# A change to a kernel

A Trainium2 kernel in raw Bass. Each change is traced through the code before it is run; then its result is given, and at the end why.

## The inputs

The reference program's inputs, by name, type and shape:

~~~text
x: float32 [16, 64, 256]
ctx_2048: float32 [16, 64, 256]
g_xattn: float32 [1]
g_ffn: float32 [1]
L0_xattn_gamma: float32 []
L0_ffn_w_gate: float32 [1024, 256]
L0_ffn_w_up: float32 [1024, 256]
L0_ffn_w_down: float32 [256, 1024]
L0_ffn_ln_weight: float32 [1024]
~~~

## The kernel

This version passes the check below.

~~~python
import concourse.bass as bass
from concourse import mybir
from contextlib import ExitStack
F32 = mybir.dt.float32
BF16 = mybir.dt.bfloat16
ALU = mybir.AluOpType
ACT = mybir.ActivationFunctionType
AX = mybir.AxisListType
P = 128
UNITS, ROWS, COLS = 16, 64, 256
HEADS, DH = 8, 8
INNER = 1024
TILES = UNITS * ROWS // P
KC = COLS // P
IC = INNER // P
BUFS = 4
LN_EPS, CLIP_EPS, RMS_EPS = 1e-5, 1e-5, 1e-6
QMAX = 127.0
ROUND = 1.5 * 2.0 ** 23
SHIFT_ROW = 96
TWO_ONES = 1.0 + 0x3F80 / 2.0 ** 23
LEAD = 5
ITERS = UNITS // BUFS
DMA = 16
FREE = 2
FREE1 = 1
def high_half(ap):
    return ap.bitcast(BF16).rearrange("p (n two) -> p n two", two=2)[:, :, 1]
def build(nc, xh_d, kh_d, vt_d, xtok_d, gx_d, gf_d, gamma_d, wg_d, wu_d, wd_d, lnw_d, scr_q, scr_k, scr_o, scr_i, out_d):
    ctx = ExitStack()
    with ctx:
        def sb(name, shape, dt):
            return ctx.enter_context(nc.sbuf_tensor(name, shape, dt))
        def ps(name, shape, dt):
            return ctx.enter_context(nc.psum_tensor(name, shape, dt))
        def sem(name):
            return ctx.enter_context(nc.semaphore(name))
        FREE_N = HEADS * COLS
        HALF = FREE_N // 2
        qf = sb("qf", [P, FREE_N], F32)
        kf = sb("kf", [P, FREE_N], F32)
        rq = sb("rq", [P, FREE_N], F32)
        rk = sb("rk", [P, FREE_N], F32)
        qp = sb("qp", [P, 3, FREE_N], BF16)
        kp = sb("kp", [P, 3, FREE_N], BF16)
        qs = sb("qs", [P, BUFS, FREE_N], BF16)
        ks = sb("ks", [P, BUFS, FREE_N], BF16)
        zrow = sb("zrow", [2, FREE_N], BF16)
        vt = sb("vt", [P, KC, UNITS * ROWS], F32)
        vw = sb("vw", [P, 2, KC, HEADS, 32], F32)
        pr = sb("pr", [P, 8, KC, COLS], F32)
        mx = sb("mx", [P, 2, 2 * HEADS], F32)
        mp = sb("mp", [2 * HEADS, 2, P], BF16)
        osb = sb("osb", [P, 2, COLS], F32)
        num = sb("num", [P, TILES, COLS], F32)
        den = sb("den", [P, TILES, COLS // DH], F32)
        inv = sb("inv", [P, TILES, COLS // DH], F32)
        invt = sb("invt", [P, 2, COLS], F32)
        stats = sb("stats", [P, HEADS, 6], F32)
        mv = sb("mv", [P, HEADS, 2], F32)
        ve = sb("ve", [P, HEADS], F32)
        rs = sb("rs", [P, HEADS], F32)
        mhalf = sb("mhalf", [P, HEADS], F32)
        ident = sb("ident", [P, P], F32)
        identb = sb("identb", [P, P], BF16)
        ones = sb("ones", [P, P], F32)
        gates = sb("gates", [P, 3], F32)
        tg = sb("tg", [P, 2], F32)
        warm = sb("warm", [P, 1], F32)
        cx = sb("cx", [P, 1], F32)
        x1 = sb("x1", [P, TILES, COLS], F32)
        wf = sb("wf", [P, 3, 2 * INNER], F32)
        wt = sb("wt", [P, 3, 2 * INNER], BF16)
        wgt = wt[:, 0, :].rearrange("p (c n) -> p c n", c=KC)
        wut = wt[:, 1, :].rearrange("p (c n) -> p c n", c=KC)
        wdt = wt[:, 2, :].rearrange("p (c n) -> p c n", c=IC)
        wsum = sb("wsum", [P, 3], F32)
        wmean = sb("wmean", [P, 3], F32)
        winv = sb("winv", [P, 3], F32)
        lnw = sb("lnw", [P, INNER], F32)
        cd = sb("cd", [P, 1], F32)
        st2 = sb("st2", [P, TILES, 6], F32)
        mv2 = sb("mv2", [P, TILES, 2], F32)
        ve2 = sb("ve2", [P, TILES], F32)
        rs2 = sb("rs2", [P, TILES], F32)
        xn = kf[:, :].rearrange("p (t n) -> p t n", t=TILES)
        yr = qf[:, 0:INNER]
        z = rq[:, :].rearrange("p (r h n) -> p r h n", r=2, h=2)
        y = rk[:, :].rearrange("p (r n) -> p r n", r=2)
        xi = sb("xi", [P, TILES, COLS], BF16)
        am = sb("am", [P, TILES], F32)
        ams = sb("ams", [P, TILES], F32)
        asc = sb("asc", [P, TILES], F32)
        gsc = sb("gsc", [P, TILES], F32)
        usc = sb("usc", [P, TILES], F32)
        uri = sb("uri", [P, TILES], F32)
        eu2 = sb("eu2", [P, TILES], F32)
        xt = sb("xt", [P, KC, P], BF16)
        sg = sb("sg", [P, 2, 512], F32)
        sq = sb("sq", [P, INNER], BF16)
        yi = sb("yi", [P, INNER], BF16)
        ht = sb("ht", [P, IC, P], BF16)
        ss, ym, vh, fh, ah, rc, sh, osc = (
            sb(n, [P, 2], F32) for n in ("ss", "ym", "vh", "fh", "ah", "rc", "sh", "osc"))
        ot = sb("ot", [P, 2, COLS], F32)
        s2 = [ps(f"s2_{n}", [P, 2, 512], F32) for n in range(2)]
        mb = [ps(f"mb_{n}", [P, 512], F32) for n in range(2)]
        mtb = ps("mtb", [P, 512], F32)
        ob = ps("ob", [P, 2, COLS], F32)
        xtp = mb[0][:, 0:128].bitcast(BF16).rearrange("p (c n) -> p c n", c=KC)
        op_ = mb[1][:, 0:COLS]
        wsp = mtb[:, P:P + 3]
        htp = mtb[:, :].bitcast(BF16).rearrange("p (c n) -> p c n", c=IC)
        xh_in = [sem(f"xh_in{n}") for n in range(2)]
        kh_in = [sem(f"kh_in{n}") for n in range(2)]
        vt_in = sem("vt_in"); gate_in = sem("gate_in")
        xtok_in = sem("xtok_in"); lnw_in = sem("lnw_in")
        w_in = [sem(f"w_in{n}") for n in range(3)]
        pool_step = sem("pool_step"); q_clear = sem("q_clear"); k_clear = sem("k_clear")
        zero_set = sem("zero_set"); consts = sem("consts")
        stat = sem("stat"); mean_var = sem("mean_var"); var_eps = sem("var_eps"); rstd = sem("rstd")
        normed = sem("normed"); rq_done = sem("rq_done"); rk_done = sem("rk_done")
        q3_done = sem("q3_done"); k3_done = sem("k3_done")
        k1_cast = sem("k1_cast"); k2_cast = sem("k2_cast"); q1_cast = sem("q1_cast"); q2_cast = sem("q2_cast")
        parts_out = [sem(f"parts_out{n}") for n in range(2)]
        first_in = sem("first_in")
        stack_in = [sem(f"stack_in{n}") for n in range(BUFS)]
        shift_in = [sem(f"shift_in{n}") for n in range(BUFS)]
        max_scored = sem("max_scored"); max_taken = sem("max_taken")
        max_turned = sem("max_turned"); max_cast = sem("max_cast"); max_cut = sem("max_cut")
        scored = sem("scored"); exp_done = sem("exp_done"); v_filled = sem("v_filled")
        pv_done = sem("pv_done"); o_copied = sem("o_copied")
        sums_out = [sem(f"sums_out{n}") for n in range(2)]; osb_free = sem("osb_free")
        shipped = [sem(f"shipped{n}") for n in range(2)]
        den_inv = sem("den_inv"); den_gated = sem("den_gated")
        inv_out = [sem(f"inv_out{n}") for n in range(2)]; inv_in = [sem(f"inv_in{n}") for n in range(2)]
        att_done = sem("att_done"); finished = sem("finished")
        tanhed = sem("tanhed"); gated = sem("gated")
        w_abs = sem("w_abs"); w_summed = sem("w_summed"); w_stat = sem("w_stat"); w_rounded = sem("w_rounded"); w_cut = sem("w_cut")
        w_ready = sem("w_ready")
        a_stat = sem("a_stat"); a_mean = sem("a_mean"); a_var = sem("a_var"); a_rstd = sem("a_rstd")
        a_normed = sem("a_normed"); a_max = sem("a_max"); a_scale = sem("a_scale"); a_round = sem("a_round")
        scales = sem("scales"); x_int = sem("x_int")
        x_turned = sem("x_turned"); x_copied = sem("x_copied")
        gu_done = sem("gu_done"); silued = sem("silued"); z_done = sem("z_done"); squared = sem("squared")
        y_done = sem("y_done"); y_max = sem("y_max"); b_step = sem("b_step"); b_var = sem("b_var")
        b_rstd = sem("b_rstd"); y_scale = sem("y_scale"); y_scaled = sem("y_scaled"); y_int = sem("y_int")
        h_turned = sem("h_turned"); h_copied = sem("h_copied"); down_done = sem("down_done")
        o_ready = sem("o_ready"); o_out = [sem("o_out0"), sem("o_out1")]
        passed = [sem(f"passed{n}") for n in range(4)]
        block = ctx.enter_context(nc.Block())
        STACK0 = [2 * DMA] * BUFS
        SHIFT = 2 * DMA
        STACK = 3 * DMA
        @block.sync
        def _(sp):
            for par in range(2):
                sp.sem_inc(o_out[par], DMA)
            for h in range(2):
                half = slice(h * HALF, (h + 1) * HALF)
                sp.dma_start(qf[:, half], xh_d[:, half]).then_inc(xh_in[h], DMA)
                sp.dma_start(kf[:, half], kh_d[:, half]).then_inc(kh_in[h], DMA)
            for n, g in enumerate((gx_d, gf_d, gamma_d)):
                sp.dma_start(gates[:, n:n + 1], g.rearrange("(a n) -> a n", a=1).to_broadcast((P, 1))).then_inc(gate_in, DMA)
            def part_to_dram(scr, at, src, n, h):
                half = slice(h * HALF, (h + 1) * HALF)
                sp.dma_start(scr[:, at, :, half], src[:, n, half]).then_inc(parts_out[h], DMA)
            def parts_to_dram(which, h):
                for key, n, done in which:
                    sp.wait_ge(done, h + 1)
                    if key:
                        part_to_dram(scr_k, n, kp, n, h)
                        if n < 2:
                            part_to_dram(scr_k, n + 3, kp, n, h)
                    else:
                        part_to_dram(scr_q, n, qp, n, h)
            parts = [(True, 0, k1_cast), (True, 1, k2_cast), (True, 2, k3_done),
                     (False, 0, q1_cast), (False, 1, q2_cast), (False, 2, q3_done)]
            def load_stack(unit, k, lo, n_cols, arrived):
                src = scr_q[bass.ds(unit, 1), :, :, lo:lo + n_cols].rearrange("o n d c -> (o n d) c")
                sp.dma_start(qs[0:9 * DH, k, lo:lo + n_cols],
                             bass.AP(src.tensor, src.offset, [[0, 3], [FREE_N, 3 * DH], [1, n_cols]])).then_inc(arrived, DMA)
                src = scr_k[bass.ds(unit, 1), :, :, lo:lo + n_cols].rearrange("o n d c -> (o n d) c")
                sp.dma_start(ks[0:9 * DH, k, lo:lo + n_cols],
                             bass.AP(src.tensor, src.offset, [[DH * FREE_N, 3], [FREE_N, 3 * DH], [1, n_cols]])).then_inc(arrived, DMA)
            parts_to_dram(parts, 0)
            parts_to_dram(parts[:1], 1)
            sp.wait_ge(q_clear, 1)
            sp.wait_ge(k_clear, 1)
            sp.wait_ge(parts_out[0], 8 * DMA)
            load_stack(0, 0, 0, HALF, first_in)
            parts_to_dram(parts[1:], 1)
            sp.wait_ge(parts_out[1], 8 * DMA)
            load_stack(0, 0, HALF, HALF, stack_in[0])
            for unit in range(1, BUFS):
                load_stack(unit, unit, 0, FREE_N, stack_in[unit])
            sp.dma_start(vt[:, :, :], vt_d.rearrange("(c p) n -> p c n", p=P)).then_inc(vt_in, DMA)
            def next_stack(i, k):
                sp.wait_ge(scored, i * 16 + 4 * (k + 1))
                sp.sem_inc(passed[3], 1)
                sp.dma_start(qs[SHIFT_ROW:SHIFT_ROW + 2, k, :], zrow[:, :]).then_inc(stack_in[k], DMA)
                load_stack(i * BUFS + (k + BUFS), k, 0, FREE_N, stack_in[k])
            def shift_rows(i, k):
                buf = k % BUFS
                sp.wait_ge(max_cut, i * BUFS + (k + 1))
                for n in range(2):
                    row = qs[SHIFT_ROW + n:SHIFT_ROW + n + 1, buf, :].rearrange("o (h q) -> o h q", q=P)
                    sp.dma_start(row, mp[:, n, :]).then_inc(shift_in[buf], DMA)
            def load_weight(n, w_d, chunks):
                sp.dma_start(wf[:, n, :].rearrange("p (c n) -> p c n", c=chunks),
                             w_d.rearrange("(c p) n -> p c n", p=P)).then_inc(w_in[n], DMA)
            shift_rows(0, 0)
            load_weight(0, wg_d, KC)
            load_weight(1, wu_d, KC)
            shift_rows(0, 1)
            load_weight(2, wd_d, IC)
            def inv_to_dram(i, m):
                sp.wait_ge(den_gated, i * 2 + (m + 1))
                sp.sem_inc(passed[3], 1)
                sp.dma_start(scr_i[bass.ds(i * 2 + m, 1)].rearrange("o p n -> (o p) n"),
                             inv[:, bass.ds(i * 2 + m, 1), :].rearrange("p o n -> p (o n)")).then_inc(inv_out[m % 2], DMA)
            def inv_by_token(i, m):
                par = m % 2
                sp.wait_ge(att_done, i * 2 + (m - 1 + FREE))
                sp.sem_inc(passed[3], 1)
                sp.wait_ge(inv_out[par], i * DMA + (m // 2 + 1) * DMA)
                sp.sem_inc(passed[3], 1)
                src = scr_i[bass.ds(i * 2 + m, 1)].rearrange("o p n -> (o p) n")
                src = bass.AP(src.tensor, src.offset, [[COLS, 2 * HEADS], [0, DH], [1, COLS]])
                sp.dma_start(invt[:, par, :], src).then_inc(inv_in[par], DMA)
            def turn(i, k, first, last):
                if not last:
                    next_stack(i, k)
                if k == 3 and not first:
                    inv_to_dram(i, -1)
                if not last or k + 2 < BUFS:
                    shift_rows(i, k + 2)
                if k == 0 and not first:
                    inv_to_dram(i, -2)
                if k == 1 and not first:
                    inv_by_token(i, -2)
                if k == 3 and not first:
                    inv_by_token(i, -1)
            for k in range(BUFS):
                turn(0, k, True, False)
                if k == 1:
                    sp.dma_start(x1[:, :, :], xtok_d.rearrange("(t p) n -> p t n", p=P)).then_inc(xtok_in, DMA)
                    sp.dma_start(lnw[:, :], lnw_d.rearrange("(a n) -> a n", a=1).to_broadcast((P, INNER))).then_inc(lnw_in, DMA)
            with sp.Fori(1, ITERS - 1) as i:
                for k in range(BUFS):
                    turn(i, k, False, False)
            for k in range(BUFS):
                turn(ITERS - 1, k, False, True)
            for m in range(2):
                inv_to_dram(ITERS - 1, m)
                inv_by_token(ITERS - 1, m)
            out_v = out_d.rearrange("(t p) n -> t p n", p=P)
            with sp.Fori(0, TILES // 2) as i:
                for par in range(2):
                    sp.wait_ge(o_ready, i * 2 + (par + 1 + FREE1))
                    sp.sem_inc(passed[3], 1)
                    sp.dma_start(out_v[bass.ds(i * 2 + par, 1)].rearrange("o p n -> (o p) n"), ot[:, par, :]).then_inc(o_out[par], DMA)
            for par in range(2):
                sp.wait_ge(o_out[par], (TILES // 2 + 1) * DMA)
        @block.gpsimd
        def _(pool):
            pool.sem_inc(att_done, FREE)
            steps = [0]
            def step(ins):
                steps[0] += 1
                ins.then_inc(pool_step, 1)
                pool.wait_ge(pool_step, steps[0])
            step(nc.gpsimd.memset(mhalf[:, :], -0.5))
            nc.gpsimd.memset(ks[64:P, :, :].bitcast(F32), 0.0).then_inc(k_clear, 1)
            pool.wait_ge(k_clear, 1)
            for h in range(2):
                pool.wait_ge(var_eps, h + 1)
                nc.gpsimd.tensor_tensor(rs[:, 4 * h:4 * h + 4], ve[:, 4 * h:4 * h + 4], mhalf[:, 0:4], ALU.pow).then_inc(rstd, 1)
                half = slice(h * HALF, (h + 1) * HALF)
                pool.wait_ge(rk_done, h + 1)
                nc.gpsimd.tensor_tensor(kp[:, 2, half], rk[:, half], high_half(rk[:, half]), ALU.subtract).then_inc(k3_done, 1)
            step(nc.gpsimd.memset(zrow[:, :].bitcast(F32), 0.0))
            nc.gpsimd.memset(ks[SHIFT_ROW:SHIFT_ROW + 2, :, :].bitcast(F32), TWO_ONES).then_inc(consts, 1)
            pool.wait_ge(consts, 1)
            step(nc.gpsimd.memset(ones[:, :], 1.0))
            for m in (ident, identb):
                step(nc.gpsimd.memset(m[:, :], 0.0))
                nc.gpsimd.affine_select(out=m[:, :], in_=m[:, :], compare_op=ALU.not_equal, fill=1.0,
                                        base=0, pattern=[[-1, P]], channel_multiplier=1).then_inc(consts, 1)
            step(nc.gpsimd.memset(vw[:, :, :, :, :], 0.0))
            for buf in range(2):
                for a in range(2):
                    step(nc.gpsimd.memset(vw[:, buf, :, 4 * a:4 * a + 4, 16 * a + 8:16 * a + 16], 1.0))
            pool.wait_ge(vt_in, DMA)
            def fill_values(unit, buf):
                for c in range(KC):
                    for a in range(2):
                        dst = vw[:, buf, c, 4 * a:4 * a + 4, 16 * a:16 * a + 8]
                        src = vt[:, c, bass.ds(unit * ROWS, ROWS)].rearrange("p (g a d) -> p g a d", a=2, d=DH)[:, :, a, :]
                        nc.gpsimd.tensor_copy(dst, src).then_inc(v_filled, 1)
            for unit in range(2):
                fill_values(unit, unit)
            def send(i, k):
                pool.wait_ge(o_copied, i * BUFS + (k + 1 + FREE1))
                pool.sem_inc(passed[0], 1)
                pool.dma_start(scr_o[bass.ds(i * BUFS + k, 1)].rearrange("o p n -> (o p) n"), osb[:, k % 2, :]).then_inc(sums_out[k % 2], DMA)
            def fetch(i, k):
                r, tile, unit = k % 2, i * 2 + k // 2, i * BUFS + k
                pool.wait_ge(sums_out[r], i * 2 * DMA + (k // 2 + 1) * DMA)
                pool.sem_inc(osb_free, 1)
                base = scr_o[bass.ds(unit, 1)].rearrange("o p n -> (o p) n")
                pool.dma_start(num[ROWS * r:ROWS * (r + 1), bass.ds(tile, 1), :].rearrange("p o n -> p (o n)"),
                               bass.AP(base.tensor, base.offset, [[2 * DH * COLS, HEADS], [COLS, DH], [1, COLS]])).then_inc(shipped[r], DMA)
                base = scr_o[bass.ds(unit, 1), DH:DH + 1].rearrange("o p n -> (o p) n")
                pool.dma_start(den[ROWS * r:ROWS * (r + 1), bass.ds(tile, 1), :].rearrange("p o n -> p (o n)"),
                               bass.AP(base.tensor, base.offset, [[2 * DH * COLS, HEADS], [COLS // DH, DH], [1, COLS // DH]])).then_inc(shipped[r], DMA)
            def refill(i, k):
                pool.wait_ge(pv_done, i * 8 + (2 * (k + 1) + FREE))
                fill_values(i * BUFS + (k + 2), k % 2)
            def add_attention(i, m):
                tile, par = i * 2 + m, m % 2
                att = num[:, bass.ds(tile, 1), :].rearrange("p o n -> p (o n)")
                xin = x1[:, bass.ds(tile, 1), :].rearrange("p o n -> p (o n)")
                pool.wait_ge(inv_in[par], i * DMA + (m // 2 + 1) * DMA)
                pool.sem_inc(passed[0], 1)
                nc.gpsimd.tensor_tensor(att, att, invt[:, par, :], ALU.mult).then_inc(att_done, 1)
                pool.wait_ge(att_done, i * 2 + (m + 1 + FREE))
                pool.sem_inc(passed[0], 1)
                nc.gpsimd.tensor_tensor(xin, xin, att, ALU.add).then_inc(finished, 1)
            def rstd_x(n, t0, count):
                pool.wait_ge(a_var, n + 1)
                nc.gpsimd.tensor_tensor(rs2[:, t0:t0 + count], ve2[:, t0:t0 + count], mhalf[:, 0:count], ALU.pow).then_inc(a_rstd, 1)
            def turn(i, k, first, last):
                if not last or k + 2 < BUFS:
                    refill(i, k)
                send(i, k)
                if not (first and k == 0):
                    fetch(i, k - 1)
                if k >= 2 and not first:
                    add_attention(i, k - 4)
            for k in range(BUFS):
                turn(0, k, True, False)
            pool.wait_ge(xtok_in, DMA)
            with pool.Fori(1, ITERS - 1) as i:
                for k in range(BUFS):
                    turn(i, k, False, False)
            for k in range(BUFS):
                if k == 1:
                    rstd_x(0, 0, 4)
                turn(ITERS - 1, k, False, True)
            fetch(ITERS - 1, BUFS - 1)
            def rstd_h(t, par):
                pool.wait_ge(b_var, t + 1)
                nc.gpsimd.tensor_tensor(fh[:, par:par + 1], vh[:, par:par + 1], mhalf[:, 0:1], ALU.pow).then_inc(b_rstd, 1)
            def weigh(t, par, first):
                pool.wait_ge(z_done, t * 2 + 2)
                if not first:
                    pool.wait_ge(y_max, t - 1)
                nc.gpsimd.tensor_tensor(y[:, par, :], z[:, par, :, :].rearrange("p a n -> p (a n)"), lnw[:, :], ALU.mult).then_inc(y_done, 1)
            def scale_y(t, par, first):
                pool.wait_ge(y_scale, t + 1)
                if not first:
                    pool.wait_ge(y_int, t)
                pool.sem_inc(passed[0], 1)
                nc.gpsimd.tensor_scalar(yr, y[:, par, :], sh[:, par:par + 1], ROUND, ALU.mult, ALU.add).then_inc(y_scaled, 1)
                pool.wait_ge(y_scaled, t + 1)
            def period(t, m, lo, hi):
                par = m % 2
                if m - 1 >= lo and m - 1 < hi:
                    rstd_h(t + (m - 1), 1 - par)
                if m < hi:
                    weigh(t + m, par, lo == 0 and m < 2)
                if m - 1 >= lo and m - 1 < hi:
                    scale_y(t + (m - 1), 1 - par, lo == 0 and m - 1 < 1)
            pool.wait_ge(lnw_in, DMA)
            rstd_x(1, 4, 2)
            period(0, 0, 0, TILES)
            add_attention(ITERS, -2)
            period(0, 1, 0, TILES)
            add_attention(ITERS, -1)
            rstd_x(2, 6, 2)
            period(0, 2, 0, TILES)
            period(0, 3, 0, TILES)
            with pool.Fori(2, TILES // 2) as i:
                for m in range(2):
                    period(i * 2, m, -9, 99)
            period(0, TILES, 0, TILES)
        @block.scalar
        def _(act):
            act.sem_inc(exp_done, FREE)
            act.sem_inc(osb_free, FREE)
            act.sem_inc(o_copied, FREE1)
            def cast(dst, n, src, h, ready, at, done):
                half = slice(h * HALF, (h + 1) * HALF)
                act.wait_ge(ready, at)
                nc.scalar.activation(dst[:, n, half], high_half(src[:, half]), ACT.Copy).then_inc(done, 1)
            cast(kp, 0, kf, 0, kh_in[0], DMA, k1_cast)
            cast(kp, 0, kf, 1, kh_in[1], DMA, k1_cast)
            for h in range(2):
                cast(kp, 1, rk, h, rk_done, h + 1, k2_cast)
                cast(qp, 0, qf, h, normed, 4 * (h + 1), q1_cast)
                cast(qp, 1, rq, h, rq_done, h + 1, q2_cast)
            act.wait_ge(gate_in, 3 * DMA)
            nc.scalar.activation(tg[:, :], gates[:, 0:2], ACT.Tanh).then_inc(tanhed, 1)
            def exps(i, b):
                act.wait_ge(pv_done, i * 8 + (b + 1))
                for pair in range(2):
                    act.wait_ge(scored, i * 16 + (2 * b + pair + 1))
                    slot = 4 * (b % 2) + 2 * pair
                    nc.scalar.activation(pr[:, slot:slot + 2, :, :].rearrange("p h c n -> p h (c n)"), s2[pair][:, :, :],
                                         ACT.Exp, scale=float(DH) ** -0.5).then_inc(exp_done, 1)
            def copy_sums(i, k):
                r = k % 2
                act.wait_ge(osb_free, i * BUFS + (k + 1))
                act.wait_ge(pv_done, i * 8 + (2 * k + 2 + FREE))
                nc.scalar.activation(osb[:, r, :], ob[:, r, :], ACT.Copy).then_inc(o_copied, 1)
            def cast_maxima(i, k):
                first = isinstance(i, int) and i == 0 and k == 0
                act.wait_ge(max_turned, i * BUFS + (k + 1))
                if not first:
                    act.wait_ge(shift_in[(k - 1) % BUFS], i * SHIFT + ((k - 1) // BUFS + 1) * SHIFT)
                nc.scalar.activation(mp[:, 0, :], mtb[0:2 * HEADS, 0:P], ACT.Copy).then_inc(max_cast, 1)
            def sum_weight(n):
                act.wait_ge(w_in[n], DMA)
                nc.scalar.activation(wt[:, n, :], wf[:, n, :], ACT.Abs, accum_out=wsum[:, n:n + 1]).then_inc(w_abs, 1)
            cast_maxima(0, 0)
            cast_maxima(0, 1)
            exps(0, 0)
            def round_weight(i, n):
                w = wf[:, n, bass.ds((i - 1) * INNER, INNER)]
                nc.scalar.activation(w, w, ACT.Copy, scale=winv[:, n:n + 1], bias=ROUND).then_inc(w_rounded, 1)
            for b in range(8):
                exps(0, b + 1)
                if b % 2:
                    copy_sums(0, b // 2)
                else:
                    cast_maxima(0, b // 2 + 2)
                if b in (1, 3, 5):
                    sum_weight(b // 2)
            act.wait_ge(w_stat, 3)
            with act.Fori(1, ITERS - 1) as i:
                for b in range(8):
                    exps(i, b + 1)
                    if b % 2:
                        copy_sums(i, b // 2)
                    else:
                        cast_maxima(i, b // 2 + 2)
                    if b in (0, 2, 4):
                        round_weight(i, b // 2)
            for b in range(8):
                if b < 7:
                    exps(ITERS - 1, b + 1)
                if b % 2:
                    copy_sums(ITERS - 1, b // 2)
                elif b // 2 + 2 < BUFS:
                    cast_maxima(ITERS - 1, b // 2 + 2)
            def copy_xt(t, first):
                act.wait_ge(x_turned, t + 1)
                if not first:
                    act.wait_ge(gu_done, t * 2)
                nc.scalar.activation(xt[:, :, :], xtp, ACT.Copy).then_inc(x_copied, 1)
            def silu(t, first):
                for h in range(2):
                    act.wait_ge(gu_done, t * 2 + (h + 1))
                    if not first:
                        act.wait_ge(z_done, t * 2 + (h - 1))
                    act.sem_inc(passed[1], 1)
                    nc.scalar.activation(sg[:, h, :], s2[h][:, 0, :], ACT.Silu,
                                         scale=gsc[:, bass.ds(t, 1)]).then_inc(silued, 1)
            def square(t, par, first):
                act.wait_ge(z_done, t * 2 + 2)
                if not (isinstance(t, int) and t == 0):
                    act.wait_ge(squared, t)
                if not first:
                    act.wait_ge(b_var, t - 1)
                    act.wait_ge(b_rstd, t - 1)
                nc.scalar.activation(sq[:, :], z[:, par, :, :].rearrange("p a n -> p (a n)"), ACT.Square,
                                     accum_out=ss[:, par:par + 1]).then_inc(squared, 1)
                act.wait_ge(squared, t + 1)
                act.sem_inc(passed[1], 1)
                nc.scalar.activation(vh[:, par:par + 1], ss[:, par:par + 1], ACT.Identity, scale=1.0 / INNER,
                                     bias=eu2[:, bass.ds(t, 1)]).then_inc(b_var, 1)
            def to_int(t):
                act.wait_ge(y_scaled, t + 1)
                act.wait_ge(h_turned, t + FREE1)
                nc.scalar.activation(yi[:, :], yr, ACT.Copy, bias=-ROUND).then_inc(y_int, 1)
            def period(t, m, lo, hi):
                if m - 2 >= lo and m - 2 < hi:
                    to_int(t + (m - 2))
                if m + 1 < hi:
                    silu(t + (m + 1), False)
                if m + 2 < hi:
                    copy_xt(t + (m + 2), False)
                if m < hi:
                    square(t + m, m % 2, lo == 0 and m < 2)
            act.wait_ge(tanhed, 1)
            nc.scalar.activation(warm[:, :], tg[:, 0:1], ACT.Silu)
            copy_xt(0, True)
            silu(0, True)
            copy_xt(1, False)
            for m in range(2):
                period(0, m, 0, TILES)
            with act.Fori(1, TILES // 2 - 1) as i:
                for m in range(2):
                    period(i * 2, m, -9, 99)
            for m in range(6, TILES + 2):
                period(0, m, 0, TILES)
        @block.vector
        def _(dve):
            dve.sem_inc(h_copied, FREE1)
            dve.sem_inc(o_ready, FREE1)
            nc.vector.memset(qs[64:P, :, :].bitcast(F32), 0.0).then_inc(q_clear, 1)
            for h in range(2):
                heads = range(4 * h, 4 * h + 4)
                half = slice(h * HALF, (h + 1) * HALF)
                dve.wait_ge(xh_in[h], DMA)
                for j in heads:
                    nc.vector.bn_stats(stats[:, j, :], qf[:, j * COLS:(j + 1) * COLS]).then_inc(stat, 1)
                for j in heads:
                    dve.wait_ge(stat, j + 1)
                    nc.vector.bn_aggr(mv[:, j, :], stats[:, j, :]).then_inc(mean_var, 1)
                dve.wait_ge(mean_var, 4 * h + 4)
                nc.vector.tensor_scalar(ve[:, 4 * h:4 * h + 4], mv[:, 4 * h:4 * h + 4, 1], LN_EPS, None, ALU.add).then_inc(var_eps, 1)
                dve.wait_ge(kh_in[h], DMA)
                nc.vector.tensor_tensor(rk[:, half], kf[:, half], high_half(kf[:, half]), ALU.subtract).then_inc(rk_done, 1)
                dve.wait_ge(rstd, h + 1)
                for j in heads:
                    cols = qf[:, j * COLS:(j + 1) * COLS]
                    nc.vector.tensor_scalar(cols, cols, mv[:, j, 0:1], rs[:, j:j + 1], ALU.subtract, ALU.mult).then_inc(normed, 1)
                dve.wait_ge(normed, 4 * h + 4)
                nc.vector.tensor_tensor(rq[:, half], qf[:, half], high_half(qf[:, half]), ALU.subtract).then_inc(rq_done, 1)
                dve.wait_ge(rq_done, h + 1)
                nc.vector.tensor_tensor(qp[:, 2, half], rq[:, half], high_half(rq[:, half]), ALU.subtract).then_inc(q3_done, 1)
            dve.wait_ge(tanhed, 1)
            nc.vector.tensor_scalar(cx[:, :], tg[:, 0:1], gates[:, 2:3], None, ALU.mult).then_inc(gated, 1)
            def maxima(i, b, cut=None):
                unit, a = b // 2, b % 2
                if a == 0 and not (isinstance(i, int) and i == 0 and b < 4):
                    dve.wait_ge(max_turned, i * 4 + (unit - 1))
                for h in range(4):
                    dve.wait_ge(max_scored, i * 32 + (4 * b + h + 1))
                    j = 4 * a + h
                    nc.vector.tensor_reduce(mx[:, unit % 2, 2 * j:2 * j + 2], mb[h % 2][:, :].rearrange("p (c n) -> p c n", c=KC),
                                            axis=AX.X, op=ALU.max, negate=True).then_inc(max_taken, 1)
                    if cut is not None and h == 1:
                        cut_maxima(i, cut)
            def cut_maxima(i, k):
                dve.wait_ge(max_cast, i * BUFS + (k + 1))
                nc.vector.tensor_tensor(mp[:, 1, :], mtb[0:2 * HEADS, 0:P], mp[:, 0, :], ALU.subtract).then_inc(max_cut, 1)
            def invert(i, m):
                tile = i * 2 + m
                for r in range(2):
                    dve.wait_ge(shipped[r], i * 4 * DMA + (m + 1) * 2 * DMA)
                d = den[:, bass.ds(tile, 1), :].rearrange("p o n -> p (o n)")
                v = inv[:, bass.ds(tile, 1), :].rearrange("p o n -> p (o n)")
                nc.vector.reciprocal(d, d).then_inc(den_inv, 1)
                dve.wait_ge(den_inv, i * 2 + (m + 1))
                nc.vector.tensor_scalar(v, d, cx[:, 0:1], None, ALU.mult).then_inc(den_gated, 1)
            for b in range(8):
                maxima(0, b, b // 2 - 1 if b in (2, 4, 6) else None)
            dve.wait_ge(gated, 1)
            def weigh_means():
                dve.wait_ge(w_summed, 1)
                nc.vector.tensor_scalar(wmean[:, :], wsp, 1.0 / (COLS * INNER), CLIP_EPS, ALU.mult, ALU.max).then_inc(w_stat, 1)
                dve.wait_ge(w_stat, 1)
                nc.vector.reciprocal(winv[:, :], wmean[:, :]).then_inc(w_stat, 1)
                nc.vector.tensor_scalar(cd[:, :], wmean[:, 2:3], tg[:, 1:2], 1.0 / QMAX, ALU.mult, ALU.mult).then_inc(w_stat, 1)
            def turn(i, first):
                for b in range(8):
                    if first and b == 4:
                        weigh_means()
                    maxima(i + 1, b, b // 2 - 1 if b % 2 == 0 else None)
                    if b == 2 and not first:
                        invert(i, -1)
                    if b == 6:
                        invert(i, 0)
            turn(0, True)
            with dve.Fori(1, ITERS - 1) as i:
                turn(i, False)
            cut_maxima(ITERS - 1, BUFS - 1)
            def stats_x(n, t0, count):
                tiles, cols = range(t0, t0 + count), slice(t0, t0 + count)
                for t in tiles:
                    dve.wait_ge(finished, t + 1)
                    nc.vector.bn_stats(st2[:, t, :], x1[:, t, :]).then_inc(a_stat, 1)
                for t in tiles:
                    dve.wait_ge(a_stat, t + 1)
                    nc.vector.bn_aggr(mv2[:, t, :], st2[:, t, :]).then_inc(a_mean, 1)
                dve.wait_ge(a_mean, t0 + count)
                nc.vector.tensor_scalar(ve2[:, cols], mv2[:, cols, 1], LN_EPS, None, ALU.add).then_inc(a_var, 1)
            def quantise_x(n, t0, count):
                tiles, cols = range(t0, t0 + count), slice(t0, t0 + count)
                dve.wait_ge(a_rstd, n + 1)
                for t in tiles:
                    nc.vector.tensor_scalar(xn[:, t, :], x1[:, t, :], mv2[:, t, 0:1], rs2[:, t:t + 1],
                                            ALU.subtract, ALU.mult).then_inc(a_normed, 1)
                for t in tiles:
                    dve.wait_ge(a_normed, t + 1)
                    nc.vector.tensor_reduce(am[:, t:t + 1], xn[:, t, :], axis=AX.X, op=ALU.max,
                                            apply_absolute_value=True).then_inc(a_max, 1)
                dve.wait_ge(a_max, t0 + count)
                nc.vector.tensor_scalar(ams[:, cols], am[:, cols], CLIP_EPS, 1.0 / QMAX, ALU.max, ALU.mult).then_inc(a_scale, 1)
                dve.wait_ge(a_scale, 2 * n + 1)
                nc.vector.reciprocal(asc[:, cols], ams[:, cols]).then_inc(a_scale, 1)
                nc.vector.tensor_scalar(usc[:, cols], ams[:, cols], wmean[:, 1:2], None, ALU.mult).then_inc(scales, 1)
                nc.vector.tensor_scalar(gsc[:, cols], ams[:, cols], wmean[:, 0:1], None, ALU.mult).then_inc(scales, 1)
                dve.wait_ge(scales, 4 * n + 1)
                nc.vector.reciprocal(uri[:, cols], usc[:, cols]).then_inc(scales, 1)
                dve.wait_ge(scales, 4 * n + 3)
                nc.vector.scalar_tensor_tensor(out=eu2[:, cols], in0=uri[:, cols], scalar=RMS_EPS, in1=uri[:, cols],
                                               op0=ALU.mult, op1=ALU.mult).then_inc(scales, 1)
                dve.wait_ge(a_scale, 2 * n + 2)
                for t in tiles:
                    last = nc.vector.tensor_scalar(xn[:, t, :], xn[:, t, :], asc[:, t:t + 1], ROUND, ALU.mult, ALU.add)
                    last.then_inc(a_round, 1)
                for t in tiles:
                    dve.wait_ge(a_round, t + 1)
                    nc.vector.tensor_scalar(xi[:, t, :], xn[:, t, :], -ROUND, None, ALU.add).then_inc(x_int, 1)
            stats_x(0, 0, 4)
            def cast_weight(n):
                dve.wait_ge(w_rounded, 4 + n)
                nc.vector.tensor_scalar(wf[:, n, :], wf[:, n, :], ROUND - 1.0, ROUND + 1.0, ALU.max, ALU.min).then_inc(w_cut, 1)
                dve.wait_ge(w_cut, n + 1)
                nc.vector.tensor_scalar(wt[:, n, :], wf[:, n, :], -ROUND, None, ALU.add).then_inc(w_ready, 1)
            cast_weight(0)
            invert(ITERS - 1, -1)
            quantise_x(0, 0, 4)
            cast_weight(1)
            invert(ITERS - 1, 0)
            cast_weight(2)
            def gate_up(t, par, first):
                for h in range(2):
                    dve.wait_ge(silued, t * 2 + (h + 1))
                    if not first and h == 0:
                        dve.wait_ge(squared, t - 1)
                        dve.wait_ge(y_done, t - 1)
                    nc.vector.tensor_tensor(z[:, par, h, :], s2[h][:, 1, :], sg[:, h, :], ALU.mult).then_inc(z_done, 1)
            def max_h(t, par):
                dve.wait_ge(y_done, t + 1)
                nc.vector.tensor_reduce(ym[:, par:par + 1], y[:, par, :], axis=AX.X, op=ALU.max,
                                        apply_absolute_value=True).then_inc(y_max, 1)
            def scale_h(t, par):
                n = (lambda m: t * 3 + m)
                col = slice(par, par + 1)
                dve.wait_ge(b_rstd, t + 1)
                dve.wait_ge(y_max, t + 1)
                nc.vector.tensor_scalar(ah[:, col], ym[:, col], fh[:, col], CLIP_EPS, ALU.mult, ALU.max).then_inc(b_step, 1)
                dve.wait_ge(b_step, n(1))
                nc.vector.reciprocal(rc[:, col], ah[:, col]).then_inc(b_step, 1)
                nc.vector.tensor_scalar(osc[:, col], ah[:, col], cd[:, :], None, ALU.mult).then_inc(b_step, 1)
                dve.wait_ge(b_step, n(3))
                nc.vector.tensor_scalar(sh[:, col], rc[:, col], fh[:, col], QMAX, ALU.mult, ALU.mult).then_inc(y_scale, 1)
            def copy_ht(t):
                dve.wait_ge(h_turned, t + (1 + FREE1))
                dve.wait_ge(down_done, t + FREE1)
                nc.vector.tensor_copy(ht[:, :, :], htp).then_inc(h_copied, 1)
            def result(t, par, stored):
                dve.wait_ge(down_done, t + (1 + FREE1))
                dve.wait_ge(o_out[par], stored)
                xin = x1[:, bass.ds(t, 1), :].rearrange("p o n -> p (o n)")
                nc.vector.scalar_tensor_tensor(out=ot[:, par, :], in0=op_, scalar=osc[:, par:par + 1], in1=xin,
                                               op0=ALU.mult, op1=ALU.add).then_inc(o_ready, 1)
            def period(i, m, lo, hi, between=None):
                t, par = i * 2, m % 2
                if m < hi:
                    gate_up(t + m, par, lo == 0 and m < 2)
                if between is not None:
                    between()
                if m - 1 >= lo and m - 1 < hi:
                    max_h(t + (m - 1), 1 - par)
                if m - 3 >= lo and m - 3 < hi:
                    result(t + (m - 3), 1 - par, i * DMA + ((m - 3) // 2 + 1) * DMA)
                if m - 1 >= lo and m - 1 < hi:
                    scale_h(t + (m - 1), 1 - par)
                if m - 2 >= lo and m - 2 < hi:
                    copy_ht(t + (m - 2))
            period(0, 0, 0, TILES)
            stats_x(1, 4, 2)
            period(0, 1, 0, TILES, lambda: (quantise_x(1, 4, 2), invert(ITERS - 1, 1)))
            period(0, 2, 0, TILES, lambda: stats_x(2, 6, 2))
            period(0, 3, 0, TILES, lambda: quantise_x(2, 6, 2))
            with dve.Fori(2, TILES // 2) as i:
                for m in range(2):
                    period(i, m, -9, 99)
            for m in range(TILES, TILES + 3):
                period(0, m, 0, TILES)
        @block.tensor
        def _(pe):
            pe.sem_inc(pv_done, FREE)
            pe.sem_inc(h_turned, FREE1)
            pe.sem_inc(down_done, FREE1)
            def buf_of(b):
                return b // 2 % BUFS
            def columns(stack, b, j, c):
                return stack[:, buf_of(b), j * COLS + c * P:j * COLS + (c + 1) * P]
            def head(stack, b, j):
                return stack[:, buf_of(b), j * COLS:(j + 1) * COLS]
            def score_for_max(i, b, h):
                start = isinstance(i, int) and i == 0 and b == 0
                j = 4 * (b % 2) + h
                if start and h == 0:
                    pe.wait_ge(first_in, 2 * DMA)
                elif h == 0 and (b % 2 == 0 or isinstance(i, int) and i == 0 and b == 1):
                    pe.wait_ge(stack_in[buf_of(b)], i * STACK + (b // 8 * STACK + STACK0[buf_of(b)]))
                if not (start and h < 2):
                    pe.wait_ge(max_taken, i * 32 + (4 * b + h - 1))
                for c in range(KC):
                    mm = nc.tensor.matmul(mb[h % 2][:, c * COLS:(c + 1) * COLS], columns(qs, b, j, c), head(ks, b, j),
                                          start=True, stop=True)
                mm.then_inc(max_scored, 1)
            def score(i, b, h):
                j = 4 * (b % 2) + h
                pair = h // 2
                if h == 0 and b % 2 == 0:
                    pe.wait_ge(shift_in[buf_of(b)], i * SHIFT + (b // 8 + 1) * SHIFT)
                if h % 2 == 0:
                    pe.wait_ge(exp_done, i * 16 + (2 * b + pair + 1))
                for c in range(KC):
                    mm = nc.tensor.matmul(s2[pair][:, h % 2, c * COLS:(c + 1) * COLS], columns(ks, b, j, c), head(qs, b, j),
                                          start=True, stop=True)
                if h % 2:
                    mm.then_inc(scored, 1)
            def values(i, b, c):
                unit, a = b // 2, b % 2
                r = unit % 2
                if c == 0:
                    pe.wait_ge(exp_done, i * 16 + (2 * b + 2 + FREE))
                if a == 0 and c == 0:
                    pe.wait_ge(v_filled, i * 16 + 4 * (unit + 1))
                    pe.wait_ge(o_copied, i * 4 + (unit + 1))
                for g in range(4):
                    mm = nc.tensor.matmul(ob[32 * g:32 * g + 32, r, :], vw[:, r, c, 4 * a + g, :],
                                          pr[:, 4 * (b % 2) + g, c, :],
                                          start=(a == 0 and c == 0), stop=(a == 1 and c == KC - 1))
                if c == KC - 1:
                    mm.then_inc(pv_done, 1)
            def turn_maxima(i, k):
                if not (isinstance(i, int) and i == 0 and k == 0):
                    pe.wait_ge(max_cut, i * 4 + k)
                pe.wait_ge(max_taken, i * 32 + 8 * (k + 1))
                nc.tensor.transpose(mtb[0:2 * HEADS, 0:P], mx[:, k % 2, :], ident[:, :]).then_inc(max_turned, 1)
            def batch(i, b, more_max, more_scores, turn):
                for h in range(4):
                    if more_max:
                        score_for_max(i, b + LEAD, h)
                    if more_scores:
                        score(i, b + 1, h)
                    if h % 2:
                        values(i, b, h // 2)
                    if turn and h == 0:
                        turn_maxima(i, b // 2 + 2)
            pe.wait_ge(consts, 3)
            pe.wait_ge(q_clear, 1)
            pe.wait_ge(k_clear, 1)
            for b in range(LEAD):
                for h in range(4):
                    score_for_max(0, b, h)
                if b % 2:
                    turn_maxima(0, b // 2)
            for h in range(4):
                score(0, 0, h)
            for b in range(8):
                if b == 7:
                    pe.wait_ge(max_cut, LEAD)
                    pe.wait_ge(w_abs, 3)
                    nc.tensor.matmul(wsp, ones[:, :], wsum[:, :], start=True, stop=True).then_inc(w_summed, 1)
                    pe.wait_ge(w_stat, 1)
                batch(0, b, True, True, b % 2 == 1)
            with pe.Fori(1, ITERS - 1) as i:
                for b in range(8):
                    batch(i, b, True, True, b % 2 == 1)
            for b in range(8):
                batch(ITERS - 1, b, b + LEAD < 8, b < 7, b % 2 == 1 and b // 2 + 2 < BUFS)
            def turn_x(t, first):
                pe.wait_ge(x_int, t + 1)
                if not first:
                    pe.wait_ge(x_copied, t)
                for c in range(KC):
                    mm = nc.tensor.transpose(xtp[:, c, :], xi[:, t, c * P:(c + 1) * P] if isinstance(t, int)
                                             else xi[:, bass.ds(t, 1), c * P:(c + 1) * P].rearrange("p o n -> p (o n)"), identb[:, :])
                mm.then_inc(x_turned, 1)
            def gate_up(t, first):
                pe.wait_ge(x_copied, t + 1)
                for h in range(2):
                    if not first:
                        pe.wait_ge(z_done, t * 2 + (h - 1))
                    for n, w in enumerate((wgt, wut)):
                        for c in range(KC):
                            mm = nc.tensor.matmul(s2[h][:, n, :], xt[:, c, :], w[:, c, h * 512:(h + 1) * 512],
                                                  start=(c == 0), stop=(c == KC - 1))
                    mm.then_inc(gu_done, 1)
            def turn_h(t):
                pe.wait_ge(y_int, t + 1)
                pe.wait_ge(h_copied, t + FREE1)
                for c in range(IC):
                    mm = nc.tensor.transpose(htp[:, c, :], yi[:, c * P:(c + 1) * P], identb[:, :])
                mm.then_inc(h_turned, 1)
            def down(t):
                pe.wait_ge(h_copied, t + (1 + FREE1))
                pe.wait_ge(o_ready, t + FREE1)
                for c in range(IC):
                    mm = nc.tensor.matmul(op_, ht[:, c, :], wdt[:, c, :], start=(c == 0), stop=(c == IC - 1))
                mm.then_inc(down_done, 1)
            def period(t, m, lo, hi):
                if m + 1 < hi:
                    gate_up(t + (m + 1), False)
                if m - 2 >= lo and m - 2 < hi:
                    turn_h(t + (m - 2))
                if m + 2 < hi:
                    turn_x(t + (m + 2), False)
                if m - 2 >= lo and m - 2 < hi:
                    down(t + (m - 2))
            turn_x(0, True)
            pe.wait_ge(w_ready, 2)
            gate_up(0, True)
            turn_x(1, False)
            for m in range(2):
                period(0, m, 0, TILES)
            pe.wait_ge(w_ready, 3)
            with pe.Fori(1, TILES // 2 - 1) as i:
                for m in range(2):
                    period(i * 2, m, -9, 99)
            for m in range(TILES - 2, TILES + 2):
                period(0, m, 0, TILES)
def kernel(**inputs):
    import numpy as np
    import concourse.bacc as bacc
    from concourse.bass_utils import run_bass_kernel_spmd as run
    a = {k: np.asarray(v) for k, v in inputs.items()}
    def by_head_row(t):
        return t.reshape(UNITS, HEADS // 2, 2, DH, COLS).transpose(0, 3, 2, 1, 4).reshape(P, HEADS * COLS)
    arrays = {
        "xh": by_head_row(a["x"]),
        "kh": by_head_row(a["ctx_2048"]),
        "vt": a["ctx_2048"].transpose(2, 0, 1).reshape(COLS, UNITS * ROWS),
        "xtok": a["x"].reshape(UNITS * ROWS, COLS),
        "gx": a["g_xattn"].reshape(1),
        "gf": a["g_ffn"].reshape(1),
        "gamma": a["L0_xattn_gamma"].reshape(1),
        "wg": a["L0_ffn_w_gate"].T,
        "wu": a["L0_ffn_w_up"].T,
        "wd": a["L0_ffn_w_down"].T,
        "lnw": a["L0_ffn_ln_weight"],
    }
    arrays = {"in_" + k: np.ascontiguousarray(v) for k, v in arrays.items()}
    nc = bacc.Bacc("TRN2", target_bir_lowering=False, num_devices=1)
    args = [nc.dram_tensor(k, v.shape, mybir.dt.from_np(v.dtype), kind="ExternalInput").ap() for k, v in arrays.items()]
    scratch = [nc.dram_tensor("scr_q", (UNITS, 3, DH, HEADS * COLS), BF16, kind="Internal").ap(),
               nc.dram_tensor("scr_k", (UNITS, 5, DH, HEADS * COLS), BF16, kind="Internal").ap(),
               nc.dram_tensor("scr_o", (UNITS, P, COLS), F32, kind="Internal").ap(),
               nc.dram_tensor("scr_i", (TILES, P, COLS // DH), F32, kind="Internal").ap()]
    out = nc.dram_tensor("out_x", (UNITS * ROWS, COLS), F32, kind="ExternalOutput").ap()
    build(nc, *args, *scratch, out)
    r = run(nc, [arrays], core_ids=[0])
    return r.results[0]["out_x"].reshape(UNITS, ROWS, COLS)
~~~

## The check

Each version is built for the chip and then run in the instruction-level simulator with its race detector on. The run must end, and the outputs must be finite and agree with the reference within bounds. A version can fail by a data race, a semaphore race, a deadlock, NaN or inf, wrong values, a read of memory that it has not written, or a refusal by the build. The simulator fills memory that was never written with NaN and refuses most reads of bytes that still belong to an earlier tile. The race detector takes semaphore waits and drains, with what follows from them, as order. Queue order serves between TensorE's matmuls and transposes, except in the row-tile case below; on another engine it does not order a compute instruction's write after an earlier compute instruction's read, whatever the distance. It also counts as data races, when nothing orders them, two engines on one PSUM bank and 32-partition quadrant, reads included; two matmuls from different row tiles of one tiling mode into one bank and quadrant; and two Pool instructions in which different Q7 cores both read or both write the same 16 partitions, the cores being counted from each operand's start partition. A wait on an engine's compute instruction covers its earlier compute instructions. Most reads of SBUF or PSUM bytes last written under another tensor's name are refused, padding included.

## Change 1, to the kernel above

~~~diff
--- before.py
+++ after.py
@@ -279,14 +279,16 @@
                 half = slice(h * HALF, (h + 1) * HALF)
                 pool.wait_ge(rk_done, h + 1)
                 nc.gpsimd.tensor_tensor(kp[:, 2, half], rk[:, half], high_half(rk[:, half]), ALU.subtract).then_inc(k3_done, 1)
-            step(nc.gpsimd.memset(zrow[:, :].bitcast(F32), 0.0))
-            nc.gpsimd.memset(ks[SHIFT_ROW:SHIFT_ROW + 2, :, :].bitcast(F32), TWO_ONES).then_inc(consts, 1)
-            pool.wait_ge(consts, 1)
+                if h == 0:
+                    pool.wait_ge(k3_done, 1)
+                    nc.gpsimd.memset(ks[SHIFT_ROW:SHIFT_ROW + 2, :, :].bitcast(F32), TWO_ONES).then_inc(consts, 1)
+                    pool.wait_ge(consts, 1)
             step(nc.gpsimd.memset(ones[:, :], 1.0))
             for m in (ident, identb):
                 step(nc.gpsimd.memset(m[:, :], 0.0))
                 nc.gpsimd.affine_select(out=m[:, :], in_=m[:, :], compare_op=ALU.not_equal, fill=1.0,
                                         base=0, pattern=[[-1, P]], channel_multiplier=1).then_inc(consts, 1)
+            step(nc.gpsimd.memset(zrow[:, :].bitcast(F32), 0.0))
             step(nc.gpsimd.memset(vw[:, :, :, :, :], 0.0))
             for buf in range(2):
                 for a in range(2):
@@ -749,13 +751,14 @@
                         values(i, b, h // 2)
                     if turn and h == 0:
                         turn_maxima(i, b // 2 + 2)
-            pe.wait_ge(consts, 3)
+            pe.wait_ge(consts, 1)
             pe.wait_ge(q_clear, 1)
             pe.wait_ge(k_clear, 1)
             for b in range(LEAD):
                 for h in range(4):
                     score_for_max(0, b, h)
                 if b % 2:
+                    pe.wait_ge(consts, 3)
                     turn_maxima(0, b // 2)
             for h in range(4):
                 score(0, 0, h)
~~~

### Trace

1. The diff in order.
 - Pool, removed after the `h` loop: the `zrow` memset (a `pool_step`), the `ks[96:98]` memset with `TWO_ONES` (`consts` 1) and its wait.
 - Pool, added inside the loop at `h == 0`: a wait `k3_done` ≥ 1, the same `ks` memset incrementing `consts`, and a wait `consts` ≥ 1.
 - Pool, added after both `affine_select`s: the `zrow` memset as a step.
 - PE: the first wait falls from `consts` 3 to 1, and `consts` ≥ 3 now stands before each `turn_maxima(0, b // 2)` at b = 1 and 3.

2. Does the earlier `ks` memset collide with other writes of `ks`? The wide clear `ks[64:P]` is followed by `pool.wait_ge(k_clear, 1)`, so rows 96-97 are zeroed first. `load_stack` writes `ks[0:72]` only, so DMAs never touch rows 96-97. The operand is 2 partitions by 4·2048 BF16 seen as 4096 F32, the same legal operand as before.

3. Is it safe among Pool neighbours, since the Trainium skill's GPSIMD page says consecutive Pool instructions are no barrier between cores? The memset starts at partition 96, while `kp[:, 2, half]` is written from partition 0, so core counting differs over partitions 96-111. The wait `k3_done` ≥ 1 completes that subtraction and, under the check, the earlier `pow` into `rs`. Afterwards `consts` ≥ 1 finishes the memset before the h = 1 `pow` and subtraction. Both sides are fenced. After the loop, `ones`, `ident`, `identb`, `zrow` and `vw` all start at partition 0, and the next instruction there has no differing core split.

4. Semaphore values. `k3_done`: the h = 0 subtraction gives 1, and the h = 1 one is issued only after Pool's wait, so 1 has a single source; SP waits for 1 and 2 as before. `consts`: `ks` gives 1; Pool waits on it; `ident` gives 2; the stepped `identb` memset then waits, covering that select; `identb` gives 3. PE waits 1, 3, 3. No wait can be met by a different increment. `pool_step` counts follow program order through `steps[0]`, so moving a step only renumbers it.

5. What does PE lose before its first matmuls? With `consts` ≥ 1 it knows `k_clear` and the `TWO_ONES` rows. `score_for_max(0, 0, h)` reads `qs` and `ks` columns 0-1023, all partitions: rows 0-71 under `first_in` ≥ 32, the rest under `q_clear`, `k_clear` and `consts` 1. Row 96-97 of `qs` is zero and of `ks` is written. No identity is used. At b = 1, `stack_in[0]` covers the second half, then `consts` ≥ 3 precedes the first `transpose` with `ident`. `identb` and `ones` are read far later, under the same knowledge. Nothing is read unwritten.

6. Can the new waits form a cycle? Pool at h = 0 needs `var_eps` 1 and `rk_done` 1 from DVE, then only its own work; at h = 1 it needs `var_eps` 2 and `rk_done` 2. DVE reaches those by `rstd` 1, issued by Pool before the new wait. PE enters none of this. Pool then reaches `consts` 3 without PE, so PE's wait at b = 1 ends.

7. `zrow` is now written after `consts` 3; what orders its first read? `next_stack(0, 0)` does `sp.wait_ge(scored, 4)` and then reads `zrow`. `scored` gets 1 and 2 from `score(0, 0, h)`. In `batch(0, 0)`, `score(0, 1, 1)` gives 3, then `values(0, 0, 0)` waits `v_filled` ≥ 4, then `score(0, 1, 3)` gives 4. So the fourth increment is behind the `v_filled` wait.

8. The four `v_filled` increments come from `fill_values(0, 0)`, KC·2 = 4 copies. They follow the `zrow` step, whose `pool.wait_ge(pool_step, ...)` has completed the memset. The chain is memset, step wait, copies, `v_filled` 4, PE, `scored` 4, SP. Later `next_stack` calls, k = 1 (8), k = 2 (12), k = 3 (16) and the middle trips, are later on SP; the last trip issues none. The read is ordered.

9. Does `v_filled` depend on SP passing `next_stack`? It needs `vt_in`, and the `vt` DMA is issued before any `turn`. `shift_rows(0, 0)` for `score(0, 0, 0)` also precedes the first turn. No cycle appears.

10. Forecast: no fault is met. The riskiest new access is SP's read of the later-written `zrow`, closed by `pe.wait_ge(v_filled, ...)` in `values` ahead of the fourth `scored`; next is the `ks` memset at partition 96, closed by `pool.wait_ge(k3_done, 1)` and `pool.wait_ge(consts, 1)`. A pass is expected.

Verdict before the run: it passes the check (chance of passing: 94 in 100).

### Result

The version passed the check.

## Why change 1 passed

A near version failed with a data race:

~~~text
RaceCondition: Serialization hazard (Pool instruction with Q7 core 6 writing SBUF partitions 96-111 then Pool instruction with Q7 core 0 writing SBUF partitions 96-111): the earlier instruction is Pool instruction #9 and engine Pool is only synchronized with Pool instructions through #6 when the current instruction issues; two Q7 cores both reading, or both writing, the same 16 SBUF partitions at the same time can corrupt data and hang the Pool engine (seen on trn2 hardware). Make the Pool engine wait for the earlier instruction's completion before it issues the current one.
Earlier instruction:
[cut]
~~~

From that version to this one:

~~~diff
--- before.py
+++ after.py
@@ -281,6 +281,7 @@
                 nc.gpsimd.tensor_tensor(kp[:, 2, half], rk[:, half], high_half(rk[:, half]), ALU.subtract).then_inc(k3_done, 1)
                 if h == 0:
+                    pool.wait_ge(k3_done, 1)
                     nc.gpsimd.memset(ks[SHIFT_ROW:SHIFT_ROW + 2, :, :].bitcast(F32), TWO_ONES).then_inc(consts, 1)
-            pool.wait_ge(consts, 1)
+                    pool.wait_ge(consts, 1)
             step(nc.gpsimd.memset(ones[:, :], 1.0))
             for m in (ident, identb):
~~~

The place most easily broken is the early `memset` of `ks[SHIFT_ROW:SHIFT_ROW + 2, :, :]`. Its operand starts at partition 96, so core 0 serves partitions 96-111. The Pool instructions just before it, the `pow` into `rs` and the subtraction into `kp[:, 2, half]`, start at partition 0, so core 6 serves those partitions. All of them write, and queue order does not hold the cores apart. The rule comes from the check and the message; the Trainium skill's GPSIMD page also says that consecutive Pool instructions are no barrier between cores.

`pool.wait_ge(k3_done, 1)` keeps it right: it waits for the h = 0 subtraction and covers the `pow` before it. The near version lacks that line. Its message names core 6 writing 96-111, then core 0 writing 96-111. The later instruction is likely this `memset`, and #9 is likely the subtraction, since the message names no operands.

The near version also has `pool.wait_ge(consts, 1)` after the loop. Here it stands inside, before the h = 1 writes from partition 0. That opposite order, core 0 then core 6, is not what the message shows; its failure alone is not run.

In the first kernel, `step(nc.gpsimd.memset(zrow[:, :].bitcast(F32), 0.0))` stood before the `ks` memset, and its `pool_step` wait covered the subtractions.

On a chip. No chip run of this version is shown, and a pass in the simulator leaves that open.

The trace in hindsight. Step 3 decided it: it found the differing core split over partitions 96-111 and closed both sides with the `k3_done` and `consts` waits. Its first fence is the one tied to the near version's message; the second is supported by the code, with no separate run.

The recounts hold: `consts` reaches 3, `KC`·2 gives 4 `v_filled` increments, and `scored` 4 comes after the `v_filled` wait in `values(0, 0, 0)`. The pass settles, for the simulator, the doubts about the later `zrow` write, the lowered PE wait and a possible cycle. No step rests on left-out lines. Step 3 does not mention that the moved `zrow` step had been the fence in the first kernel.

To carry over. When a Pool write starting at partition 96 is moved next to Pool writes starting at partition 0, check for a completion wait both before and after it, and check whether a step moved away had been supplying one.
